# A change to a kernel

A Trainium2 kernel in Tile. Each change is traced through the code before it is run; then its result is given, and at the end why.

## The inputs

From the reference program:

~~~python
kernel_name = 'mk_xattn_seq_d1_seqx_r2_4a6faf'
~~~

The reference program's inputs, by name, type and shape:

~~~text
x: float32 [2, 2048, 512]
ctx_1024: float32 [2, 77, 512]
L0_xattn_enc_in_w: float32 [1536, 512]
L0_xattn_enc_in_b: float32 [1536]
L0_xattn_enc_out_w: float32 [512, 512]
L0_xattn_enc_out_b: float32 [512]
L0_xattn_enc_ff1_w: float32 [2048, 512]
L0_xattn_enc_ff1_b: float32 [2048]
L0_xattn_enc_ff2_w: float32 [512, 2048]
L0_xattn_enc_ff2_b: float32 [512]
L0_xattn_enc_n1_s: float32 [512]
L0_xattn_enc_n1_b: float32 [512]
L0_xattn_enc_n2_s: float32 [512]
L0_xattn_enc_n2_b: float32 [512]
L0_xattn_enc_rel: float32 [256, 16]
L0_xattn_dec_sa_in_w: float32 [1536, 512]
L0_xattn_dec_sa_in_b: float32 [1536]
L0_xattn_dec_sa_out_w: float32 [512, 512]
L0_xattn_dec_sa_out_b: float32 [512]
L0_xattn_dec_ca_in_w: float32 [1536, 512]
L0_xattn_dec_ca_in_b: float32 [1536]
L0_xattn_dec_ca_out_w: float32 [512, 512]
L0_xattn_dec_ca_out_b: float32 [512]
L0_xattn_dec_ff1_w: float32 [2048, 512]
L0_xattn_dec_ff1_b: float32 [2048]
L0_xattn_dec_ff2_w: float32 [512, 2048]
L0_xattn_dec_ff2_b: float32 [512]
L0_xattn_dec_n1_s: float32 [512]
L0_xattn_dec_n1_b: float32 [512]
L0_xattn_dec_n2_s: float32 [512]
L0_xattn_dec_n2_b: float32 [512]
L0_xattn_dec_n3_s: float32 [512]
L0_xattn_dec_n3_b: float32 [512]
L0_xattn_dec_rel_self: float32 [256, 16]
L0_xattn_dec_rel_cross: float32 [256, 16]
~~~

## The kernel

This version passes the check below. Parts that the changes do not touch are left out, as marked.

~~~python
import math
from contextlib import ExitStack
import concourse.bass as bass
import concourse.tile as tile
from concourse import mybir
from concourse.bass import ts
from concourse.masks import make_identity
from concourse._compat import with_exitstack
F32 = mybir.dt.float32
AF = mybir.ActivationFunctionType
ALU = mybir.AluOpType
AX = mybir.AxisListType
PSUM = bass.MemoryType.PSUM
DRAM = bass.MemoryType.DRAM
P = 128
B, T, S, D = 2, 2048, 77, 512
H, HD, DFF = 16, 32, 2048
NC = D // P
NF = DFF // P
HC = P // HD
MB = 512
NMB = T // MB
TB = MB // P
EPS = 1e-6
# ... lines 25 to 31 stand in the diff
    ("dec_n3_s", D), ("dec_n3_b", D),
    ("enc_in_b", 3 * D), ("dec_sa_in_b", 3 * D), ("dec_ca_in_b", 3 * D),
    ("enc_ff1_b", DFF), ("dec_ff1_b", DFF),
]
_COL, NVEC = {}, 0
for _n, _w in _VECS:
    _COL[_n] = NVEC
    NVEC += _w // P
_ROWS = ["enc_bv", "enc_out_b", "enc_ff2_b", "sa_bv", "dec_sa_out_b", "ca_bv", "dec_ca_out_b", "dec_ff2_b"]
LT = 384
RB = 32
NREL = 2 * P - 1
@with_exitstack
def tile_encoder_decoder(ctx: ExitStack, tc: tile.TileContext, ins, out):
    nc = tc.nc
    x, src = ins["x"], ins["ctx_1024"]
    out_rows = out.rearrange("b (m t p) d -> b m p t d", p=P, t=TB)
    x_rows = x.rearrange("b (m t p) d -> b m p t d", p=P, t=TB)
    def wchunk(name, c0, n=D):
        return ins[name][:, c0 : c0 + n].rearrange("(c p) o -> p c o", p=P)
    const = ctx.enter_context(tc.tile_pool(name="const", bufs=1))
    dram = ctx.enter_context(tc.tile_pool(name="dram", bufs=1, space=DRAM))
    ident = const.tile([P, P], F32, name="ident")
    make_identity(nc, ident)
    mhalf = const.tile([P, TB], F32, name="mhalf")
# ... lines 57 to 64 stand in the diff
    def bcast_row(pool, name):
        t = pool.tile([P, D], F32, name=f"row_{name}", tag=f"row_{name}")
        i = _ROWS.index(name)
        nc.sync.dma_start(t, ins["rows"][i : i + 1, :].to_broadcast([P, D]))
        return t
    tz = []
    with tc.tile_pool(name="rel", bufs=1) as rp:
        rel = rp.tile([H, 3, NREL], F32, name="rel")
        nc.sync.dma_start(rel, ins["rel"].rearrange("m h u -> h m u"))
        v = rp.tile([H, 3, LT], F32, name="v")
        nc.vector.memset(v, 0.0)
        for m in range(3):
            nc.vector.tensor_scalar(
                v[:, m, P : P + NREL], rel[:, m, :], rel[:, m, 0:1], None, ALU.subtract
            )
        nc.vector.memset(v[:, 1, 2 * P : LT], NEG)
        for m in range(3):
            z = dram.tile([H, RB + 1, LT], F32, name=f"tz{m}", tag=f"tz{m}")
            nc.sync.dma_start(z[:, :RB, :], v[:, m : m + 1, :].to_broadcast([H, RB, LT]))
            tz.append(z)
    def bias_tile(dst, m, nq, nk, off):
        flat = tz[m].rearrange("h b t -> h (b t)")
        for r0 in range(0, nq, RB):
            n = min(RB, nq - r0)
            o = off - r0
            skew = flat[:, o : o + RB * (LT - 1)].rearrange("h (b u) -> b h u", u=LT - 1)
            nc.sync.dma_start(dst[r0 : r0 + n], skew[:n, :, :nk])
    def layernorm(sb, sm, xs, npart):
        n = len(xs)
        st = sm.tile([P, TB, 6], F32, name="bnst", tag="bnst")
        mv = sm.tile([P, TB, 2], F32, name="bnmv", tag="bnmv")
        for i, xi in enumerate(xs):
            nc.vector.bn_stats(st[:npart, i, :], xi)
            nc.vector.bn_aggr(mv[:npart, i, :], st[:npart, i, :])
        ve = sm.tile([P, TB], F32, name="ve", tag="ve")
        nc.vector.tensor_scalar_add(ve[:npart, :n], mv[:npart, :n, 1], EPS)
        rs = sm.tile([P, TB], F32, name="rstd", tag="rstd")
        nc.gpsimd.tensor_tensor(rs[:npart, :n], ve[:npart, :n], mhalf[:npart, :n], ALU.pow)
        for i, xi in enumerate(xs):
            xn = sb.tile([P, D], F32, name="xn", tag="xn", bufs=2)[:npart]
            nc.vector.tensor_scalar(
                xn, xi, mv[:npart, i, 0:1], rs[:npart, i : i + 1], ALU.subtract, ALU.mult
            )
            yield i, xn
    def transposed(ps, tag, xn, npart, dst, scale=None, bias=None):
        pt = ps.tile([P, NC, P], F32, name="pt_" + tag, tag=tag)
        for c in range(NC):
            nc.tensor.transpose(pt[:, c, :npart], xn[:, ts(c, P)], ident[:npart, :npart])
        if scale is None:
            nc.vector.tensor_copy(dst, pt[:, :, :npart])
            return
        for c in range(NC):
            if c % 2:
                nc.scalar.activation(
                    dst[:, c, :], pt[:, c, :npart], AF.Identity, bias=vec(bias, c), scale=vec(scale, c)
                )
            else:
                nc.vector.tensor_scalar(
                    dst[:, c, :], pt[:, c, :npart], vec(scale, c), vec(bias, c), ALU.mult, ALU.add
                )
    def project(ps, tag, w, xT, n, done, nout=NC):
        for o in range(nout):
            mm = ps.tile([P, MB], F32, name="pr_" + tag, tag=tag)
            for c in range(NC):
                nc.tensor.matmul(
                    mm[:, :n], w[:, c, ts(o, P)], xT[:, c, :n], start=(c == 0), stop=(c == NC - 1)
                )
            done(o, mm[:, :n])
    def rows_of(ps, tag, xT, w, nrow, nch=NC):
        mm = ps.tile([P, D], F32, name="ro_" + tag, tag=tag)
        for c in range(nch):
            nc.tensor.matmul(mm[:nrow, :], xT[:, c, :], w[:, c, :], start=(c == 0), stop=(c == nch - 1))
        return mm[:nrow, :]
    def q_done(dst, name):
        def done(o, mm):
            nc.vector.tensor_scalar(dst[:, o, : mm.shape[1]], mm, vec(name, o), SCALE, ALU.add, ALU.mult)
        return done
    def k_done(dst, name):
        def done(o, mm):
            nc.scalar.activation(dst[:, o, : mm.shape[1]], mm, AF.Identity, bias=vec(name, NC + o))
        return done
    def relu_done(dst, name):
        def done(o, mm, f0=0):
            f = f0 + o
            d = dst[:, f, : mm.shape[1]]
            if f % 2:
                nc.scalar.activation(d, mm, AF.Relu, bias=vec(name, f))
            else:
                nc.vector.tensor_scalar(d, mm, vec(name, f), 0.0, ALU.add, ALU.max)
        return done
    def short_attention(sb, sm, ps, qT, kT, v, nq, bias, dst):
        sc = ps.tile([P, HC, 512], F32, name="sc", tag="sc", bufs=1)
        for g in range(NC):
            for r in range(HC):
                rows = slice(r * HD, (r + 1) * HD)
                nc.tensor.matmul(
                    sc[:nq, r, ts(g, S)], qT[rows, g, :], kT[rows, g, :], start=True, stop=True
                )
        s4 = sc[:nq, :, : NC * S].rearrange("p r (g k) -> p r g k", k=S)
        pr = sb.tile([P, HC, NC, S], F32, name="pr", tag="pr", bufs=2)
        prq = pr[:nq]
        if bias is not None:
            nc.vector.tensor_tensor(prq, s4, bias.rearrange("p (g r) k -> p r g k", r=HC), ALU.add)
            s4 = prq
        mx = sm.tile([P, HC, NC], F32, name="mx4", tag="mx4")
        nc.vector.tensor_reduce(mx[:nq], s4, AX.X, ALU.max)
        wide = [nq, HC, NC, S]
        nc.vector.tensor_tensor(prq, s4, mx[:nq, :, :, None].to_broadcast(wide), ALU.subtract)
        nc.scalar.activation(prq, prq, AF.Exp)
        su = sm.tile([P, HC, NC], F32, name="su4", tag="su4")
        nc.vector.tensor_reduce(su[:nq], prq, AX.X, ALU.add)
        ri = sm.tile([P, HC, NC], F32, name="ri4", tag="ri4")
        nc.vector.reciprocal(ri[:nq], su[:nq])
        nc.gpsimd.tensor_tensor(prq, prq, ri[:nq, :, :, None].to_broadcast(wide), ALU.mult)
        ot = ps.tile([P, NC, P], F32, name="ot", tag="ot", bufs=1)
        for g in range(NC):
            pt = ps.tile([S, HC, P], F32, name="pt", tag="pt", bufs=1)
            for r in range(HC):
                nc.tensor.transpose(pt[:, r, :nq], pr[:nq, r, g, :], ident[:nq, :nq])
            pts = sb.tile([S, HC, P], F32, name="pts", tag="pts", bufs=3)
            if g % 2:
                nc.vector.tensor_copy(pts[:, :, :nq], pt[:, :, :nq])
            else:
                nc.scalar.copy(pts[:, :, :nq], pt[:, :, :nq])
            for r in range(HC):
                h = g * HC + r
                nc.tensor.matmul(
                    ot[r * HD : (r + 1) * HD, g, :nq], v[:, ts(h, HD)], pts[:, r, :nq],
# ... lines 193 to 428 stand in the diff
        tc.tile_pool(name="bsm", bufs=3) as sm,
        tc.tile_pool(name="bps", bufs=2, space=PSUM) as ps,
        tc.manual_schedule(),
    ):
        w_q = bw.tile([P, NC, D], F32, name="w_q")
# ... lines 434 to 439 stand in the diff
            for t, y in enumerate(ys):
                nc.sync.dma_start(y, y1[b][m][:, t, :])
            return ys
        def norm_steps(ys, n, row, tag, nT):
            st = sm.tile([P, TB, 6], F32, name="bnst", tag="bnst")
            mv = sm.tile([P, TB, 2], F32, name="bnmv", tag="bnmv")
            ve = sm.tile([P, TB], F32, name="ve", tag="ve")
            rs = sm.tile([P, TB], F32, name="rstd", tag="rstd")
            for t, y in enumerate(ys):
                nc.vector.bn_stats(st[:, t, :], y)
                nc.vector.bn_aggr(mv[:, t, :], st[:, t, :])
                if t % 2:
                    yield
            nc.vector.tensor_scalar_add(ve, mv[:, :, 1], EPS)
            nc.gpsimd.tensor_tensor(rs, ve, mhalf, ALU.pow)
            yield
            for t, y in enumerate(ys):
                xn = sb.tile([P, D], F32, name="xn", tag="xn", bufs=2)
                nc.vector.tensor_scalar(xn, y, mv[:, t, 0:1], rs[:, t : t + 1], ALU.subtract, ALU.mult)
                nc.gpsimd.tensor_tensor(y, y, row, ALU.add)
                yield
                pt = ps.tile([P, NC, P], F32, name="pt_n", tag=tag)
                for c in range(NC):
                    nc.tensor.transpose(pt[:, c, :], xn[:, ts(c, P)], ident)
                yield
                for c in range(NC):
                    d = nT[:, c, ts(t, P)]
                    sc, bi = vec(f"dec_{n}_s", c), vec(f"dec_{n}_b", c)
                    if c % 2:
                        nc.scalar.activation(d, pt[:, c, :], AF.Identity, bias=bi, scale=sc)
                    else:
                        nc.vector.tensor_scalar(d, pt[:, c, :], sc, bi, ALU.mult, ALU.add)
        def attend_steps(b, i, q, y):
            kT, v = ckT[:, :, ts(b, S)], cv[:, b, :]
            pr = sb.tile([P, HC, NC, S], F32, name="pr", tag="pr", bufs=2)
            mx = sm.tile([P, HC, NC], F32, name="mx4", tag="mx4")
            su = sm.tile([P, HC, NC], F32, name="su4", tag="su4")
            ri = sm.tile([P, HC, NC], F32, name="ri4", tag="ri4")
            for r0 in range(0, HC, 2):
                rr = slice(r0, r0 + 2)
                sc = ps.tile([P, 2, 512], F32, name="sc", tag="sc", bufs=1)
# ... lines 481 to 505 left out
            ot = ps.tile([P, NC, P], F32, name="ot", tag="ot", bufs=1)
# ... lines 507 to 514 left out
                pt = ps.tile([S, HC, P], F32, name="pt", tag="pt", bufs=1)
# ... lines 516 to 520 left out
                pts = sb.tile([S, HC, P], F32, name="pts", tag="pts", bufs=3)
# ... lines 522 to 529 left out
            oT = sb.tile([P, NC, P], F32, name="oT", tag="oT", bufs=2)
# ... lines 531 to 535 left out
        def cross_steps(b, m, ys, nT3):
            nT = sb.tile([P, NC, MB], F32, name="nT", tag="nT", bufs=1)
            yield from norm_steps(ys, "n2", bo, "cm", nT)
            qT = sb.tile([P, NC, MB], F32, name="qT", tag="qT")
            for o in range(NC):
# ... lines 541 to 544 left out
                q_done(qT, "dec_ca_in_b")(o, mm)
            going = []
            todo = [
                attend_steps(b, m * TB + t, qT[:, :, ts(t, P)], ys[t]) for t in range(TB)
            ]
            tick = 0
            while todo or going:
                if todo and tick % 8 == 0:
                    going.append(todo.pop(0))
                going = [g for g in going if next(g, going) is not going]
                tick += 1
                yield
            yield from norm_steps(ys, "n3", b2, "cm", nT3)
        def forward_groups(b, m, ys, nT):
            hT = sb.tile([P, NF, MB], F32, name="hT", tag="hT")
            done = relu_done(hT, "dec_ff1_b")
            for f in range(NF):
                mm = ps.tile([P, MB], F32, name="ff1", tag="mm")
                for c in range(NC):
                    nc.tensor.matmul(mm, w_1[:, c, ts(f, P)], nT[:, c, :], start=(c == 0), stop=(c == NC - 1))
                done(f, mm)
                yield
            for t in range(TB):
                mm = ps.tile([P, D], F32, name="ff2", tag="mm")
                for f in range(NF):
                    nc.tensor.matmul(mm, hT[:, f, ts(t, P)], w_2[:, f, :], start=(f == 0), stop=(f == NF - 1))
                    if f % NC == NC - 1 and f < NF - 1:
                        yield
                nc.vector.tensor_tensor(ys[t], mm, ys[t], ALU.add)
                nc.sync.dma_start(out_rows[b, m, :, t, :], ys[t])
                yield
# ... lines 576 to 581 stand in the diff
            bias_tile(cb[i], 2, P, S, 255 - P * i)
        nc.sync.dma_start(w_o, wchunk("dec_ca_out_wT", 0))
        nc.sync.dma_start(w_1, wchunk("dec_ff1_wT", 0, DFF))
        nc.sync.dma_start(w_2, ins["dec_ff2_wT"].rearrange("(c p) o -> p c o", p=P))
        CROSS, GROUPS = 72, NF + TB * NC
        def new_nT3():
            return sb.tile([P, NC, MB], F32, name="nT3", tag="nT3", bufs=2)
        nT3 = new_nT3()
        for _ in cross_steps(*steps[0], ys, nT3):
            pass
        for n, (b, m) in enumerate(steps):
            cur, nT = ys, nT3
            side = iter(())
            if n + 1 < len(steps):
                ys, nT3 = new_y(*steps[n + 1]), new_nT3()
                side = cross_steps(*steps[n + 1], ys, nT3)
            taken = 0
            for k, _ in enumerate(forward_groups(b, m, cur, nT)):
                while taken < (k + 1) * CROSS // GROUPS:
                    next(side, None)
                    taken += 1
            for _ in side:
                pass
def _laid_out(inputs):
    import numpy as np
    g = {k.removeprefix("L0_xattn_"): np.asarray(v) for k, v in inputs.items()}
    arrays = {"x": g["x"], "ctx_1024": g["ctx_1024"]}
    for n in ("enc_in_w", "enc_out_w", "enc_ff1_w", "enc_ff2_w", "dec_sa_in_w", "dec_sa_out_w",
              "dec_ca_in_w", "dec_ca_out_w", "dec_ff1_w", "dec_ff2_w"):
        arrays[n + "T"] = g[n].T
    arrays["vecs"] = np.concatenate([g[n].reshape(-1, P).T for n, _ in _VECS], axis=1)
    values = {"enc_bv": g["enc_in_b"][2 * D :], "sa_bv": g["dec_sa_in_b"][2 * D :], "ca_bv": g["dec_ca_in_b"][2 * D :]}
# ... lines 614 to 618 left out
def kernel(**inputs):
# ... lines 620 to 622 left out
    arrays, ins = {}, {}
    for name, a in _laid_out(inputs).items():
        arrays[f"in_{name}_dram"] = a
        ins[name] = nc.dram_tensor(
            f"in_{name}_dram", a.shape, mybir.dt.from_np(a.dtype), kind="ExternalInput"
        ).ap()
# ... lines 629 to 633 left out
~~~

## The check

Each version is built for the chip and then run in the instruction-level simulator with its race detector on. The run must end, and the outputs must be finite and agree with the reference within bounds. A version can fail by a data race, a semaphore race, a deadlock, NaN or inf, wrong values, a read of memory that it has not written, or a refusal by the build. The simulator fills memory that was never written with NaN and refuses most reads of bytes that still belong to an earlier tile. Tile gives a tile its slot at its first write; tiles of one tag take their slots in the order in which the code first writes them, while other ready work may be reordered; a deadlock over slots is found when the kernel is built.

## Change 1, to the kernel above

~~~diff
--- before.py
+++ after.py
@@ -25,7 +25,6 @@
 SCALE = 1.0 / math.sqrt(HD)
 NEG = -1e30
 LOWEST = -3.0e38
-GH = 2
 _VECS = [
     ("enc_n1_s", D), ("enc_n1_b", D), ("enc_n2_s", D), ("enc_n2_b", D),
     ("dec_n1_s", D), ("dec_n1_b", D), ("dec_n2_s", D), ("dec_n2_b", D),
@@ -57,8 +56,8 @@
     nc.gpsimd.memset(mhalf, -0.5)
     vecs = const.tile([P, NVEC], F32, name="vecs")
     nc.sync.dma_start(vecs, ins["vecs"])
-    ckT = const.tile([P, NC, B * S], F32, name="ckT")
-    cv = const.tile([S, B, D], F32, name="cv")
+    ckT_d = dram.tile([P, NC, B * S], F32, name="ckT_d")
+    cv_d = dram.tile([S, B, D], F32, name="cv_d")
     def vec(name, i):
         c = _COL[name] + i
         return vecs[:, c : c + 1]
@@ -193,236 +192,401 @@
                     start=True, stop=True,
                 )
         nc.scalar.copy(dst, ot[:, :, :nq])
-    with tc.tile_pool(name="saw", bufs=1) as saw:
-        w_sa = saw.tile([P, NC, 3 * D], F32, name="w_sa")
-        w_sao = saw.tile([P, NC, D], F32, name="w_sao")
-        with (
-            tc.tile_pool(name="ew", bufs=6) as ew,
-            tc.tile_pool(name="esb", bufs=1) as sb,
-            tc.tile_pool(name="esm", bufs=2) as sm,
-            tc.tile_pool(name="eps", bufs=2, space=PSUM) as ps,
-        ):
-            NS = B * S
-            def weight(view):
-                w = ew.tile([P, NC, D], F32, name="w", tag="w")
-                nc.sync.dma_start(w, view)
-                return w
-            e = sb.tile([S, B, D], F32, name="e")
-            nc.sync.dma_start(e, src.rearrange("b s d -> s b d"))
-            wq = weight(wchunk("enc_in_wT", 0))
-            wk = weight(wchunk("enc_in_wT", D))
-            wv = weight(wchunk("enc_in_wT", 2 * D))
-            bv = bcast_row(sb, "enc_bv")
-            bo = bcast_row(sb, "enc_out_b")
-            b2 = bcast_row(sb, "enc_ff2_b")
-            cbv = bcast_row(sb, "ca_bv")
-            eb = sb.tile([S, H, S], F32, name="eb")
-            bias_tile(eb, 0, S, S, 255)
-            def normed(n):
-                nT = sb.tile([P, NC, NS], F32, name="nT", tag="nT", bufs=2)
-                for b, xn in layernorm(sb, sm, [e[:, b, :] for b in range(B)], S):
-                    transposed(ps, "mm", xn, S, nT[:, :, ts(b, S)], f"enc_{n}_s", f"enc_{n}_b")
-                return nT
-            def add_row(row):
-                for b in range(B):
-                    nc.gpsimd.tensor_tensor(e[:, b, :], e[:, b, :], row[:S], ALU.add)
-            def add_back(b, mm):
-                nc.vector.tensor_tensor(e[:, b, :], mm, e[:, b, :], ALU.add)
-            nT = normed("n1")
-            qT = sb.tile([P, NC, NS], F32, name="qT")
-            kT = sb.tile([P, NC, NS], F32, name="kT")
-            project(ps, "mm", wq, nT, NS, q_done(qT, "enc_in_b"))
-            project(ps, "mm", wk, nT, NS, k_done(kT, "enc_in_b"))
-            vv = sb.tile([S, B, D], F32, name="vv")
+    with (
+        tc.tile_pool(name="ew", bufs=6) as ew,
+        tc.tile_pool(name="esb", bufs=1) as sb,
+        tc.tile_pool(name="esm", bufs=2) as sm,
+        tc.tile_pool(name="eps", bufs=2, space=PSUM) as ps,
+    ):
+        NS = B * S
+        def weight(view):
+            w = ew.tile([P, NC, D], F32, name="w", tag="w")
+            nc.sync.dma_start(w, view)
+            return w
+        e = sb.tile([S, B, D], F32, name="e")
+        nc.sync.dma_start(e, src.rearrange("b s d -> s b d"))
+        wq = weight(wchunk("enc_in_wT", 0))
+        wk = weight(wchunk("enc_in_wT", D))
+        wv = weight(wchunk("enc_in_wT", 2 * D))
+        bv = bcast_row(sb, "enc_bv")
+        bo = bcast_row(sb, "enc_out_b")
+        b2 = bcast_row(sb, "enc_ff2_b")
+        cbv = bcast_row(sb, "ca_bv")
+        eb = sb.tile([S, H, S], F32, name="eb")
+        bias_tile(eb, 0, S, S, 255)
+        def normed(n):
+            nT = sb.tile([P, NC, NS], F32, name="nT", tag="nT", bufs=2)
+            for b, xn in layernorm(sb, sm, [e[:, b, :] for b in range(B)], S):
+                transposed(ps, "mm", xn, S, nT[:, :, ts(b, S)], f"enc_{n}_s", f"enc_{n}_b")
+            return nT
+        def add_row(row):
             for b in range(B):
-                mm = rows_of(ps, "mm", nT[:, :, ts(b, S)], wv, S)
-                nc.vector.tensor_tensor(vv[:, b, :], mm, bv[:S], ALU.add)
-            wo = weight(wchunk("enc_out_wT", 0))
-            w1 = [weight(wchunk("enc_ff1_wT", i * D)) for i in range(DFF // D)]
-            add_row(bo)
-            oT = sb.tile([P, NC, NS], F32, name="oT")
+                nc.gpsimd.tensor_tensor(e[:, b, :], e[:, b, :], row[:S], ALU.add)
+        def add_back(b, mm):
+            nc.vector.tensor_tensor(e[:, b, :], mm, e[:, b, :], ALU.add)
+        nT = normed("n1")
+        qT = sb.tile([P, NC, NS], F32, name="qT")
+        kT = sb.tile([P, NC, NS], F32, name="kT")
+        project(ps, "mm", wq, nT, NS, q_done(qT, "enc_in_b"))
+        project(ps, "mm", wk, nT, NS, k_done(kT, "enc_in_b"))
+        vv = sb.tile([S, B, D], F32, name="vv")
+        for b in range(B):
+            mm = rows_of(ps, "mm", nT[:, :, ts(b, S)], wv, S)
+            nc.vector.tensor_tensor(vv[:, b, :], mm, bv[:S], ALU.add)
+        wo = weight(wchunk("enc_out_wT", 0))
+        w1 = [weight(wchunk("enc_ff1_wT", i * D)) for i in range(DFF // D)]
+        add_row(bo)
+        oT = sb.tile([P, NC, NS], F32, name="oT")
+        for b in range(B):
+            short_attention(
+                sb, sm, ps, qT[:, :, ts(b, S)], kT[:, :, ts(b, S)], vv[:, b, :], S, eb, oT[:, :, ts(b, S)]
+            )
+            add_back(b, rows_of(ps, "mm", oT[:, :, ts(b, S)], wo, S))
+        nT = normed("n2")
+        add_row(b2)
+        hT = sb.tile([P, NF, NS], F32, name="hT")
+        done = relu_done(hT, "enc_ff1_b")
+        for i, w in enumerate(w1):
+            project(ps, "mm", w, nT, NS, lambda o, mm, i=i: done(o, mm, i * NC))
+        w2 = [
+            weight(ins["enc_ff2_wT"][i * D : (i + 1) * D, :].rearrange("(c p) o -> p c o", p=P))
+            for i in range(DFF // D)
+        ]
+        mms = [ps.tile([P, D], F32, name=f"ff2_{b}", tag="mm") for b in range(B)]
+        for i, w in enumerate(w2):
             for b in range(B):
-                short_attention(
-                    sb, sm, ps, qT[:, :, ts(b, S)], kT[:, :, ts(b, S)], vv[:, b, :], S, eb, oT[:, :, ts(b, S)]
+                for c in range(NC):
+                    nc.tensor.matmul(
+                        mms[b][:S, :], hT[:, i * NC + c, ts(b, S)], w[:, c, :],
+                        start=(i == 0 and c == 0), stop=(i == len(w2) - 1 and c == NC - 1),
+                    )
+        for b in range(B):
+            add_back(b, mms[b][:S, :])
+        wk = weight(wchunk("dec_ca_in_wT", D))
+        wv = weight(wchunk("dec_ca_in_wT", 2 * D))
+        mT = sb.tile([P, NC, NS], F32, name="mT")
+        ckT = sb.tile([P, NC, NS], F32, name="ckT")
+        cv = sb.tile([S, B, D], F32, name="cv")
+        for b in range(B):
+            transposed(ps, "mm", e[:, b, :], S, mT[:, :, ts(b, S)])
+        project(ps, "mm", wk, mT, NS, k_done(ckT, "dec_ca_in_b"))
+        for b in range(B):
+            mm = rows_of(ps, "mm", mT[:, :, ts(b, S)], wv, S)
+            nc.vector.tensor_tensor(cv[:, b, :], mm, cbv[:S], ALU.add)
+        nc.sync.dma_start(ckT_d, ckT)
+        nc.sync.dma_start(cv_d, cv)
+    y1 = [
+        [dram.tile([P, TB, D], F32, name=f"y1_{b}_{m}", tag=f"y1_{b}_{m}") for m in range(NMB)]
+        for b in range(B)
+    ]
+    with (
+        tc.tile_pool(name="ac", bufs=1) as ac,
+        tc.tile_pool(name="asb", bufs=1) as sb,
+        tc.tile_pool(name="asm", bufs=3) as sm,
+        tc.tile_pool(name="aps", bufs=1, space=PSUM) as ps,
+        tc.manual_schedule(),
+    ):
+        kT = ac.tile([P, NC, T], F32, name="kT")
+        vv = ac.tile([P, T // P, D], F32, name="vv")
+        bv = bcast_row(ac, "sa_bv")
+        bo = bcast_row(ac, "dec_sa_out_b")
+        heads = ac.tile([H, NC, P], F32, name="heads")
+        nc.gpsimd.memset(heads, 1.0)
+        flat = heads.rearrange("h g c -> h (g c)")
+        nc.gpsimd.affine_select(
+            out=flat, in_=flat, compare_op=ALU.is_ge, fill=0.0, base=0,
+            pattern=[[1, D]], channel_multiplier=-HD,
+        )
+        nc.gpsimd.affine_select(
+            out=flat, in_=flat, compare_op=ALU.is_ge, fill=0.0, base=HD - 1,
+            pattern=[[-1, D]], channel_multiplier=HD,
+        )
+        def bank():
+            return ps.tile([P, 512], F32, name="s", tag="s", bufs=7)
+        def rows4(r):
+            return slice(r * HD, (r + 1) * HD)
+        nTs, qTs, ots, sums_of = {}, {}, {}, {}
+        wbig, xs, xr = {}, {}, {}
+        def small_w(c0):
+            w = sb.tile([P, NC, P], F32, name="wqk", tag="wqk", bufs=3)
+            nc.sync.dma_start(w, wchunk("dec_sa_in_wT", c0, P))
+            return w
+        def big_w(kind, b, m):
+            if wbig.get("is") != (kind, b, m):
+                w = sb.tile([P, NC, D], F32, name="wbig", tag="wbig")
+                nc.sync.dma_start(
+                    w, wchunk("dec_sa_in_wT", 2 * D) if kind == "v" else wchunk("dec_sa_out_wT", 0)
                 )
-                add_back(b, rows_of(ps, "mm", oT[:, :, ts(b, S)], wo, S))
-            nT = normed("n2")
-            add_row(b2)
-            hT = sb.tile([P, NF, NS], F32, name="hT")
-            done = relu_done(hT, "enc_ff1_b")
-            for i, w in enumerate(w1):
-                project(ps, "mm", w, nT, NS, lambda o, mm, i=i: done(o, mm, i * NC))
-            w2 = [
-                weight(ins["enc_ff2_wT"][i * D : (i + 1) * D, :].rearrange("(c p) o -> p c o", p=P))
-                for i in range(DFF // D)
-            ]
-            mms = [ps.tile([P, D], F32, name=f"ff2_{b}", tag="mm") for b in range(B)]
-            for i, w in enumerate(w2):
-                for b in range(B):
-                    for c in range(NC):
-                        nc.tensor.matmul(
-                            mms[b][:S, :], hT[:, i * NC + c, ts(b, S)], w[:, c, :],
-                            start=(i == 0 and c == 0), stop=(i == len(w2) - 1 and c == NC - 1),
-                        )
-            for b in range(B):
-                add_back(b, mms[b][:S, :])
-            wk = weight(wchunk("dec_ca_in_wT", D))
-            wv = weight(wchunk("dec_ca_in_wT", 2 * D))
-            nc.sync.dma_start(w_sa, wchunk("dec_sa_in_wT", 0, 3 * D))
-            nc.sync.dma_start(w_sao, wchunk("dec_sa_out_wT", 0))
-            mT = sb.tile([P, NC, NS], F32, name="mT")
-            for b in range(B):
-                transposed(ps, "mm", e[:, b, :], S, mT[:, :, ts(b, S)])
-            project(ps, "mm", wk, mT, NS, k_done(ckT, "dec_ca_in_b"))
-            for b in range(B):
-                mm = rows_of(ps, "mm", mT[:, :, ts(b, S)], wv, S)
-                nc.vector.tensor_tensor(cv[:, b, :], mm, cbv[:S], ALU.add)
-        y1 = [
-            [dram.tile([P, TB, D], F32, name=f"y1_{b}_{m}", tag=f"y1_{b}_{m}") for m in range(NMB)]
-            for b in range(B)
-        ]
-        with (
-            tc.tile_pool(name="ac", bufs=1) as ac,
-            tc.tile_pool(name="asb", bufs=1) as sb,
-            tc.tile_pool(name="asm", bufs=2) as sm,
-            tc.tile_pool(name="aps", bufs=4, space=PSUM) as ps,
-        ):
-            bias = ac.tile([P, H, 2 * P], F32, name="bias")
-            bias_tile(bias, 1, P, 2 * P, 127)
-            bv = bcast_row(ac, "sa_bv")
-            bo = bcast_row(ac, "dec_sa_out_b")
-            heads = ac.tile([H, NC, P], F32, name="heads")
-            nc.gpsimd.memset(heads, 1.0)
-            flat = heads.rearrange("h g c -> h (g c)")
-            nc.gpsimd.affine_select(
-                out=flat, in_=flat, compare_op=ALU.is_ge, fill=0.0, base=0,
-                pattern=[[1, D]], channel_multiplier=-HD,
-            )
-            nc.gpsimd.affine_select(
-                out=flat, in_=flat, compare_op=ALU.is_ge, fill=0.0, base=HD - 1,
-                pattern=[[-1, D]], channel_multiplier=HD,
-            )
-            kT = ac.tile([P, NC, T], F32, name="kT")
-            vv = ac.tile([P, T // P, D], F32, name="vv")
-            def new_x(b, m):
-                xts = [sb.tile([P, D], F32, name="xt", tag="xt", bufs=6) for _ in range(TB)]
-                for t, xt in enumerate(xts):
-                    nc.sync.dma_start(xt, x_rows[b, m, :, t, :])
-                return xts
-            def qkv(m, xts):
-                nT = sb.tile([P, NC, MB], F32, name="nT", tag="nT")
-                for t, xn in layernorm(sb, sm, xts, P):
-                    transposed(ps, "s", xn, P, nT[:, :, ts(t, P)], "dec_n1_s", "dec_n1_b")
-                    nc.gpsimd.tensor_tensor(xts[t], xts[t], bo, ALU.add)
-                qT = sb.tile([P, NC, MB], F32, name="qT", tag="qT")
-                project(ps, "s", w_sa[:, :, 0:D], nT, MB, q_done(qT, "dec_sa_in_b"))
-                project(ps, "s", w_sa[:, :, D : 2 * D], nT, MB, k_done(kT[:, :, ts(m, MB)], "dec_sa_in_b"))
-                for t in range(TB):
-                    mm = rows_of(ps, "s", nT[:, :, ts(t, P)], w_sa[:, :, 2 * D : 3 * D], P)
-                    nc.vector.tensor_tensor(vv[:, m * TB + t, :], mm, bv, ALU.add)
-                return qT
-            def scores(qT, i, h0, sums):
-                qc = ts(i % TB, P)
-                near = max(0, i - 1) * P
-                width = (i + 1) * P
-                pieces = [(near, width - near)] + [(k, min(512, near - k)) for k in range(0, near, 512)]
-                prs = [sb.tile([P, T], F32, name="p", tag="p", bufs=5) for _ in range(GH)]
-                mx = sm.tile([P, GH, 8], F32, name="mx", tag="mx")
-                for n, (k0, kn) in enumerate(pieces):
-                    for j in range(GH):
-                        h = h0 + j
-                        rows = slice((h % HC) * HD, (h % HC + 1) * HD)
-                        s = ps.tile([P, 512], F32, name="s", tag="s")
-                        nc.tensor.matmul(
-                            s[:, :kn], qT[rows, h // HC, qc], kT[rows, h // HC, k0 : k0 + kn],
-                            start=True, stop=True,
-                        )
-                        top = mx[:, j, n : n + 1]
-                        if n == 0:
-                            nc.vector.tensor_tensor_reduce(
-                                prs[j][:, k0 : k0 + kn], s[:, :kn], bias[:, h, 2 * P - kn : 2 * P],
-                                1.0, LOWEST, ALU.add, ALU.max, accum_out=top,
-                            )
-                        else:
-                            nc.vector.tensor_scalar(
-                                prs[j][:, k0 : k0 + kn], s[:, :kn], 1.0, None, ALU.mult, ALU.max,
-                                accum_out=top,
-                            )
-                nm = sm.tile([P, GH], F32, name="nm", tag="nm")
-                nc.vector.tensor_reduce(nm, mx[:, :, : len(pieces)], AX.X, ALU.max, negate=True)
-                for j in range(GH):
+                wbig["is"], wbig["w"] = (kind, b, m), w
+            return wbig["w"]
+        def q_job(b, m, g):
+            def run(w):
+                mm = bank()
+                for c in range(NC):
+                    nc.tensor.matmul(mm, w[:, c, :], nTs[b, m][:, c, :], start=(c == 0), stop=(c == NC - 1))
+                q = sb.tile([P, MB], F32, name="q", tag="q", bufs=3)
+                nc.vector.tensor_scalar(q, mm, vec("dec_sa_in_b", g), SCALE, ALU.add, ALU.mult)
+                qTs[b, m, g] = q
+            return lambda: small_w(g * P), run
+        def k_job(b, m, g):
+            def run(w):
+                mm = bank()
+                for c in range(NC):
+                    nc.tensor.matmul(mm, w[:, c, :], nTs[b, m][:, c, :], start=(c == 0), stop=(c == NC - 1))
+                nc.scalar.activation(
+                    kT[:, g, ts(m, MB)], mm, AF.Identity, bias=vec("dec_sa_in_b", NC + g)
+                )
+            return lambda: small_w(D + g * P), run
+        def v_job(b, m, t):
+            def run(w):
+                mm = bank()
+                for c in range(NC):
+                    nc.tensor.matmul(
+                        mm, nTs[b, m][:, c, ts(t, P)], w[:, c, :], start=(c == 0), stop=(c == NC - 1)
+                    )
+                nc.vector.tensor_tensor(vv[:, m * TB + t, :], mm, bv, ALU.add)
+            return lambda: big_w("v", b, m), run
+        def out_job(b, m, t):
+            def load():
+                x1 = sb.tile([P, D], F32, name="xr", tag="xr", bufs=1)
+                nc.sync.dma_start(x1, x_rows[b, m, :, t, :])
+                return big_w("o", b, m), x1
+            def run(loaded):
+                w, x1 = loaded
+                nc.gpsimd.tensor_tensor(x1, x1, bo, ALU.add)
+                mm = bank()
+                for c in range(NC):
+                    nc.tensor.matmul(
+                        mm, ots[b, m, c][:, ts(t, P)], w[:, c, :], start=(c == 0), stop=(c == NC - 1)
+                    )
+                nc.vector.tensor_tensor(x1, mm, x1, ALU.add)
+                nc.sync.dma_start(y1[b][m][:, t, :], x1)
+            return load, run
+        def norm_load(b, m, t):
+            x1 = sb.tile([P, D], F32, name="xt", tag="xt", bufs=2)
+            nc.sync.dma_start(x1, x_rows[b, m, :, t, :])
+            xs[b, m, t] = x1
+        def norm_stats(b, m, t):
+            x1 = xs[b, m, t]
+            st = sm.tile([P, 6], F32, name="bnst", tag="bnst")
+            mv = sm.tile([P, 2], F32, name="bnmv", tag="bnmv")
+            nc.vector.bn_stats(st, x1)
+            nc.vector.bn_aggr(mv, st)
+            rs = sm.tile([P, 2], F32, name="rstd", tag="rstd")
+            nc.vector.tensor_scalar_add(rs[:, 0:1], mv[:, 1:2], EPS)
+            nc.gpsimd.tensor_tensor(rs[:, 1:2], rs[:, 0:1], mhalf[:, 0:1], ALU.pow)
+            xs[b, m, t] = x1, mv, rs
+        def norm_turn(b, m, t):
+            x1, mv, rs = xs.pop((b, m, t))
+            if t == 0:
+                nTs[b, m] = sb.tile([P, NC, MB], F32, name="nT", tag="nT")
+            nT = nTs[b, m]
+            xn = sb.tile([P, D], F32, name="xn", tag="xn")
+            nc.vector.tensor_scalar(xn, x1, mv[:, 0:1], rs[:, 1:2], ALU.subtract, ALU.mult)
+            pt = bank()
+            for c in range(NC):
+                nc.tensor.transpose(pt[:, ts(c, P)], xn[:, ts(c, P)], ident)
+            for c in range(NC):
+                d = nT[:, c, ts(t, P)]
+                sc, bi = vec("dec_n1_s", c), vec("dec_n1_b", c)
+                if c % 2:
+                    nc.scalar.activation(d, pt[:, ts(c, P)], AF.Identity, bias=bi, scale=sc)
+                else:
+                    nc.vector.tensor_scalar(d, pt[:, ts(c, P)], sc, bi, ALU.mult, ALU.add)
+        def pieces(i):
+            n = i + 1
+            if n % 4 == 1 and n > 1:
+                sizes = [4] * ((n - 5) // 4) + [3, 2]
+            else:
+                sizes = [4] * (n // 4) + ([n % 4] if n % 4 else [])
+            out, k0 = [], 0
+            for s in sizes:
+                out.append((k0, s))
+                k0 += s
+            return out
+        units = [(b, m, g, t) for b in range(B) for m in range(NMB) for g in range(NC) for t in range(TB)]
+        parts = [pieces(m * TB + t) for b, m, g, t in units]
+        state = {}
+        biases = {}
+        def load_bias(b, m, g):
+            bi = sb.tile([P, HC, 2 * P], F32, name="bias", tag="bias", bufs=2)
+            flat = tz[1].rearrange("h b t -> h (b t)")[g * HC : (g + 1) * HC]
+            for r0 in range(0, P, RB):
+                o = P - 1 - r0
+                skew = flat[:, o : o + RB * (LT - 1)].rearrange("h (b u) -> b h u", u=LT - 1)
+                nc.sync.dma_start(bi[r0 : r0 + RB], skew[:, :, : 2 * P])
+            biases[b, m, g] = bi
+        def scores(n, j):
+            b, m, g, t = units[n]
+            i = m * TB + t
+            if j == 0:
+                st = state[n] = {
+                    "p": [sb.tile([P, T], F32, name="p", tag="p", bufs=8) for _ in range(HC)],
+                    "mx": sm.tile([P, HC, 8], F32, name="mx", tag="mx"),
+                    "nm": sm.tile([P, HC], F32, name="nm", tag="nm"),
+                    "col": 0,
+                }
+                if t == 0:
+                    sums_of[b, m, g] = sm.tile([P, TB, HC], F32, name="sums", tag="sums")
+            st = state[n]
+            k0, kn = parts[n][j]
+            last = j == len(parts[n]) - 1
+            q = qTs[b, m, g]
+            banks = [bank() for _ in range(HC)]
+            for r in range(HC):
+                nc.tensor.matmul(
+                    banks[r][:, : kn * P], q[rows4(r), ts(t, P)], kT[rows4(r), g, k0 * P : (k0 + kn) * P],
+                    start=True, stop=True,
+                )
+            far = max(0, kn - 2) if last else kn
+            col = st["col"]
+            for r in range(HC):
+                p, s, c = st["p"][r], banks[r], col
+                if far:
+                    nc.vector.tensor_scalar(
+                        p[:, k0 * P : (k0 + far) * P], s[:, : far * P], 1.0, None, ALU.mult, ALU.max,
+                        accum_out=st["mx"][:, r, c : c + 1],
+                    )
+                    c += 1
+                if last:
+                    w = (kn - far) * P
+                    nc.vector.tensor_tensor_reduce(
+                        p[:, (i + 1) * P - w : (i + 1) * P], s[:, far * P : kn * P],
+                        biases[b, m, g][:, r, 2 * P - w :], 1.0, LOWEST, ALU.add, ALU.max,
+                        accum_out=st["mx"][:, r, c : c + 1],
+                    )
+                    c += 1
+                    nm = st["nm"][:, r : r + 1]
+                    nc.vector.tensor_reduce(nm, st["mx"][:, r, :c], AX.X, ALU.max, negate=True)
                     nc.scalar.activation(
-                        prs[j][:, :width], prs[j][:, :width], AF.Exp, bias=nm[:, j : j + 1],
-                        accum_out=sums[:, h0 + j : h0 + j + 1],
+                        p[:, : (i + 1) * P], p[:, : (i + 1) * P], AF.Exp, bias=nm,
+                        accum_out=sums_of[b, m, g][:, t, r : r + 1],
                     )
-                return prs
-            evacuated = [0]
-            def values(prs, i, h0, ot):
-                nb = i + 1
-                for k0 in range(0, nb, 2):
-                    kb = min(2, nb - k0)
-                    pt = ps.tile([P, 2, GH, P], F32, name="pt", tag="pt", bufs=2)
-                    for k in range(kb):
-                        for j in range(GH):
-                            nc.tensor.transpose(pt[:, k, j, :], prs[j][:, ts(k0 + k, P)], ident)
-                    pts = sb.tile([P, 2, GH, P], F32, name="pts", tag="pts", bufs=3)
-                    if evacuated[0] % 2:
-                        nc.vector.tensor_copy(pts[:, :kb], pt[:, :kb])
+            st["col"] = c
+        def turn(n, j):
+            k0, kn = parts[n][j]
+            p = state[n]["p"]
+            pn = len(parts[n])
+            got = {}
+            if j == 0:
+                order = [[(r, k) for k in range(kn)] for r in range(HC)]
+            else:
+                order = [[(r, k) for r in range(HC)] for k in range(kn)]
+            for o, group in enumerate(order):
+                pt = bank()
+                pts = sb.tile([P, HC, P], F32, name="pts", tag="pts", bufs=6)
+                for x, (r, k) in enumerate(group):
+                    nc.tensor.transpose(pt[:, ts(x, P)], p[r][:, ts(k0 + k, P)], ident)
+                    got[r, k] = pts[:, x, :]
+                w = len(group) * P
+                if j == pn - 1 and (pn > 1 or o % 2):
+                    nc.vector.tensor_copy(pts[:, : len(group), :], pt[:, :w])
+                else:
+                    nc.scalar.copy(pts[:, : len(group), :], pt[:, :w])
+            state[n]["pts"] = got
+        def values(n, j):
+            b, m, g, t = units[n]
+            k0, kn = parts[n][j]
+            if t == 0 and j == 0:
+                state["ot"] = ps.tile([P, TB, P], F32, name="ot", tag="ot", bufs=1)
+            ot = state["ot"]
+            nb = m * TB + t + 1
+            got = state[n]["pts"]
+            for k in range(kn):
+                for r in range(HC):
+                    nc.tensor.matmul(
+                        ot[rows4(r), t, :], vv[:, k0 + k, ts(g * HC + r, HD)], got[r, k],
+                        start=(k0 + k == 0), stop=(k0 + k == nb - 1),
+                    )
+            if t == TB - 1 and j == len(parts[n]) - 1:
+                o = sb.tile([P, TB * P], F32, name="oT", tag="oT", bufs=6)
+                nc.scalar.copy(o, ot)
+                ots[b, m, g] = o
+        def divide(b, m, g):
+            ri = sm.tile([P, TB * HC], F32, name="ri", tag="ri", bufs=2)
+            nc.vector.reciprocal(ri, sums_of[b, m, g])
+            yield
+            rt = bank()
+            nc.tensor.transpose(rt[: TB * HC, :P], ri, ident)
+            riT = sm.tile([TB * HC, P], F32, name="riT", tag="riT", bufs=1)
+            nc.vector.tensor_copy(riT, rt[: TB * HC, :P])
+            yield
+            rb = bank()
+            for t in range(TB):
+                nc.tensor.matmul(rb[:, ts(t, P)], heads[:, t, :], riT, start=True, stop=True)
+            nc.vector.tensor_tensor(ots[b, m, g], rb, ots[b, m, g], ALU.mult)
+        blocks = [(b, m) for b in range(B) for m in range(NMB)]
+        NU = NC * TB
+        jobs = {n: [] for n in range(-1, len(units) + NU)}
+        light = {n: [] for n in range(-1, len(units) + NU)}
+        for x, (b, m) in enumerate(blocks):
+            u = x * NU
+            first = m == 0
+            jobs[u if first else max(u - 3, -1)].append(v_job(b, m, 0))
+            jobs[u + 1 if first else u - 2].append(v_job(b, m, 1))
+            jobs[u + 1].append(v_job(b, m, 2))
+            jobs[u + 2].append(v_job(b, m, 3))
+            jobs[max(u - 5, -1)].append(q_job(b, m, 0))
+            jobs[max(u - 4, -1)].append(k_job(b, m, 0))
+            jobs[max(u - 1, -1)].append(q_job(b, m, 1))
+            jobs[u].append(k_job(b, m, 1))
+            for g, at in ((2, 3), (3, 5)):
+                jobs[u + at].append(q_job(b, m, g))
+                jobs[u + at + 1].append(k_job(b, m, g))
+            for t in range(TB):
+                jobs[u + NU + 7 + t].append(out_job(b, m, t))
+                if x:
+                    light[u - NU + 5 + t].append(lambda b=b, m=m, t=t: norm_load(b, m, t))
+                    light[u - NU + 6 + t].append(lambda b=b, m=m, t=t: norm_stats(b, m, t))
+                    light[u - NU + 7 + t].append(lambda b=b, m=m, t=t: norm_turn(b, m, t))
+            for g in range(NC):
+                d = divide(b, m, g)
+                for k in range(3):
+                    light[u + g * TB + TB + k].append(lambda d=d: next(d, None))
+                at = u + g * TB - 3
+                light[max(at, -1)].append(lambda b=b, m=m, g=g: load_bias(b, m, g))
+        for t in range(TB):
+            norm_load(0, 0, t)
+            norm_stats(0, 0, t)
+            norm_turn(0, 0, t)
+        queue = [job for n in sorted(jobs) for job in jobs[n]]
+        loaded = []
+        def load_next():
+            if len(loaded) < len(queue):
+                loaded.append(queue[len(loaded)][0]())
+        load_next()
+        load_next()
+        ran = [0]
+        def slot(n):
+            for f in light[n]:
+                f()
+            for _, run in jobs[n]:
+                run(loaded[ran[0]])
+                ran[0] += 1
+                load_next()
+        slot(-1)
+        for j in range(len(parts[0])):
+            scores(0, j)
+        scores(1, 0)
+        end = len(units)
+        for n in range(end):
+            slot(n)
+            pn = len(parts[n])
+            for j in range(pn):
+                turn(n, j)
+                if n + 1 < end:
+                    nx = len(parts[n + 1])
+                    if j < pn - 1:
+                        if j + 1 < nx:
+                            scores(n + 1, j + 1)
                     else:
-                        nc.scalar.copy(pts[:, :kb], pt[:, :kb])
-                    evacuated[0] += 1
-                    for k in range(kb):
-                        for j in range(GH):
-                            h = h0 + j
-                            r = h % HC
-                            nc.tensor.matmul(
-                                ot[r * HD : (r + 1) * HD, h // HC, :],
-                                vv[:, k0 + k, ts(h, HD)], pts[:, k, j, :],
-                                start=(k0 + k == 0), stop=(k0 + k == nb - 1),
-                            )
-            def finish(b, i, xt, ot, sums):
-                ri = sm.tile([P, H], F32, name="ri", tag="ri")
-                nc.vector.reciprocal(ri, sums)
-                rt = ps.tile([P, 512], F32, name="rt", tag="s")
-                nc.tensor.matmul(rt[:H, :P], ri, ident, start=True, stop=True)
-                riT = sm.tile([H, P], F32, name="riT", tag="riT")
-                nc.vector.tensor_copy(riT, rt[:H, :P])
-                rb = ps.tile([P, NC, P], F32, name="rb", tag="s")
-                for g in range(NC):
-                    nc.tensor.matmul(rb[:, g, :], heads[:, g, :], riT, start=True, stop=True)
-                oT = sb.tile([P, NC, P], F32, name="oT", tag="oT")
-                nc.scalar.copy(oT, rb)
-                nc.vector.tensor_tensor(oT, ot, oT, ALU.mult)
-                mm = rows_of(ps, "s", oT, w_sao, P)
-                t = i % TB
-                nc.vector.tensor_tensor(xt, mm, xt, ALU.add)
-                nc.sync.dma_start(y1[b][i // TB][:, t, :], xt)
-            steps = [(b, m) for b in range(B) for m in range(NMB)]
-            xts = new_x(*steps[0])
-            last = None
-            ended = None
-            for n, (b, m) in enumerate(steps):
-                cur = xts
-                qT = qkv(m, cur)
-                if n + 1 < len(steps):
-                    xts = new_x(*steps[n + 1])
-                for t in range(TB):
-                    i = m * TB + t
-                    sums = sm.tile([P, H], F32, name="sums", tag="sums")
-                    ot = ps.tile([P, NC, P], F32, name="ot", tag="ot", bufs=2)
-                    for h0 in range(0, H, GH):
-                        prs = scores(qT, i, h0, sums)
-                        if last is not None:
-                            values(*last)
-                        last = (prs, i, h0, ot)
-                        if ended is not None and h0 == GH:
-                            finish(*ended)
-                            ended = None
-                    ended = (b, i, cur[t], ot, sums)
-                if m == NMB - 1:
-                    values(*last)
-                    finish(*ended)
-                    last = ended = None
+                        for k in range(pn, nx):
+                            scores(n + 1, k)
+                        if n + 2 < end:
+                            scores(n + 2, 0)
+                values(n, j)
+        for n in range(end, end + NU):
+            slot(n)
     with (
         tc.tile_pool(name="bw", bufs=1) as bw,
         tc.tile_pool(name="bsb", bufs=1) as sb,
@@ -434,6 +598,8 @@
         w_o = bw.tile([P, NC, D], F32, name="w_o")
         w_1 = bw.tile([P, NC, DFF], F32, name="w_1")
         w_2 = bw.tile([P, NF, D], F32, name="w_2")
+        ckT = bw.tile([P, NC, B * S], F32, name="ckT")
+        cv = bw.tile([S, B, D], F32, name="cv")
         cb = [bw.tile([P, H, S], F32, name=f"cb{i}") for i in range(2)]
         def new_y(b, m):
             ys = [sb.tile([P, D], F32, name="y", tag="y", bufs=8) for _ in range(TB)]
@@ -576,6 +742,8 @@
         steps = [(b, m) for b in range(B) for m in range(NMB)]
         ys = new_y(*steps[0])
         nc.sync.dma_start(w_q, wchunk("dec_ca_in_wT", 0))
+        nc.sync.dma_start(ckT, ckT_d)
+        nc.sync.dma_start(cv, cv_d)
         bo = bcast_row(bw, "dec_ca_out_b")
         b2 = bcast_row(bw, "dec_ff2_b")
         for i in range(2):
~~~

### Trace

1. Hunks in order.
 - Constants: `GH = 2` goes.
 - Const pool: `ckT`, `cv` become DRAM tiles `ckT_d`, `cv_d`.
 - Encoder: dedented, weights `w_sa`, `w_sao` dropped; `ckT`, `cv` are now tiles of pool `esb`, stored to DRAM at the end.
 - Self-attention: rewritten under `tc.manual_schedule()`, with PSUM tags `s` (7) and `ot` (1), SBUF tags `wqk`, `wbig`, `q`, `p`, `pts`, `oT`, `bias`, `xt`, `xr`, `xn`, `nT`, and job tables.
 - Cross phase: `ckT`, `cv` in pool `bw`, loaded from DRAM.

2. Names. `GH` was used only in the removed `scores`, `values` and `finish`. `ckT` and `cv` in `attend_steps` resolve at call time to the function's last binding, the `bw` tiles, loaded before the first `cross_steps`. `flat` at function level is read only by the two `affine_select` calls; `load_bias` has its own. `ps`, `sb`, `sm` rebind in the next `with`, after all closures here have run. `pieces` has a local `out`, which does not touch the parameter. `LOWEST` remains in use.

3. PSUM in the attention phase: `bank()` is [128,512] F32, 2 KiB, 7 slots; `ot` is [128,4,128] F32, 2 KiB, 1 slot. Total 8 banks, which fits exactly.

4. SBUF of the attention phase, bytes per partition. `ac`: kT 4·2048·4 = 32768; vv 16·512·4 = 32768; bv and bo 4096; heads 2048: 71680. `asb`: wqk 3·2048 = 6144; wbig 8192; q 3·2048 = 6144; xr 2048; xt 4096; nT 8192; xn 2048; bias 2·4096 = 8192; p 8·8192 = 65536; pts 6·2048 = 12288; oT 6·2048 = 12288: 135168. Sum 206848. `asm`: bnst 24, bnmv 8, rstd 8, mx 128, nm 16, sums 64, times 3; ri 64 times 2; riT 512. If small tiles are padded to 32 bytes: 3·(32+32+32+128+32+64) = 960, plus 128, plus 512 = 1600. Sum 208448. `const`: ident 512; mhalf 16, padded 32; vecs NVEC·4. The printed vectors: norm lists carry 5 pairs of 4 columns = 40, three in-biases of 12 = 36, two ff biases of 16 = 32; 108 columns, 432 bytes, padded 448. Sum 209440. The limit is about 208 KiB = 212992. The margin is about 3,400 bytes, so it fits.

5. Cross phase space: `bw` grows by ckT 4·154·4 = 2464 and cv 2·512·4 = 4096, while `const` lost the same 6560. Neutral. In the encoder phase, `esb` gains what `const` lost, and the large `saw` weights are gone.

6. Job keys. The highest key is u + NU + 7 + t at x = 7: 112+16+7+3 = 138, below len(units)+NU = 144. light: u + 12 + 4 + 2 = 130. The lowest is -1 through `max`. For x ≥ 1, `u-2`, `u-NU+5` are positive; with `first` at x = 4, u = 64. All keys exist, and every slot from -1 to 143 runs.

7. Does each unit find its q and k? Block 0: slot -1 holds q0, k0, q1; `scores(0)` and `scores(1,0)` follow. Slot 0 holds v0 then k1; slot 1 holds v1, v2; slot 2 v3; slot 3 q2; slot 4 k2; slot 5 q3; slot 6 k3. Unit n+2 begins during loop n: unit 4 (g=1) scores at loop 2, k1 ran at slot 0; unit 8 at loop 6, k2 at slot 4; unit 12 at loop 10, k3 at slot 6. Block x: q0 at u-5, k0 at u-4, unit u starts at loop u-2. Unit u+4 starts at u+2, k1 at u. All precede.

8. Does a new block overwrite kT or vv while the old is live? Within a batch, blocks write new column ranges. At x = 4 (u=64), k0 runs at slot 60 and rewrites kT[:,0,0:512] while group 0 of batch 0 last scored at unit 51: closed. k1 at slot 64 rewrites group 1 after units 52–55. v jobs for `first` start at slot 64: v0 at 64, after `values(63)` at loop 63; `values(64)` reads vv rows 0 only. v1, v2 at 65, v3 at 66. Unit 65 needs rows 0–1, 66 needs 0–2, 67 needs 0–3: met. For x not first, v0 at u-3 and v1 at u-2 write new rows.

9. Norm order. nT has one slot. For x = 1: norm_turn t runs at slots 7..10, `light` before `jobs`. The last reader of the old nT: k3 of block 0 at slot 6. New nT is first written at slot 7. q0 of block 1 at u-5 = 11, after turn 3 at 10. Met. v jobs read the old nT by slot 2. `nTs` keeps old keys, but they are not read again.

10. `xt` with 2 slots: load t at slot u-11+t, stats at +1, turn at +2. At one slot, entries were appended by t: at slot 7, the list order is turn 0 (t=0), stats 1, load 2. Turn 0 precedes load 2 in code order, so slot release precedes reuse. The opening loop does each t fully.

11. Weight queue. Two loads ahead: `load_next` is called with `len(loaded)` 2, and each run loads the next. The order of `queue` follows sorted keys and list order, the same as running. wqk has 3 slots, with at most 2 ahead plus the one just used. wbig has 1 slot: does a preload of a new kind block behind a job of the old kind? The write of a new wbig waits for the old kind's readers, which come earlier in queue order unless kinds interleave. Block x ≥ 1 non-first: v0 at u-3, v1 at u-2, v2 u+1, v3 u+2; out of block x-1 at u+7..u+10. For x+1: v0 at u+13. No interleave inside those. At x=4: v 64–66, out of block 3 at 71–74. Block 7 out at 135–138. But a preload ahead returns a tile whose readers are queued later; the DMA of the new kind can be issued while an earlier job of the old kind is yet to be traced.

12. Test that: while job a runs, `loaded` reaches two ahead. Block 0's queue is q0, k0, q1, v0, k1, v1, v2, v3, q2, k2, q3, k3, then q0(1) at 11, k0(1) at 12, v0(1) at 13, v1(1) at 14, q1(1) at 15, k1(1) at 16, v2, v3 at 17, 18. The v list and the out list are separated by q2, k2, q3, k3 at u+3..u+6; then out at u+7..u+10, then q0, k0 of the next at u+11, u+12, then v0. After out 3 runs, q0 and k0 are loaded and v0 not yet: `load_next` follows `run`, so the load of v0 is issued after q0 runs. Before the first out, v3 has run long ago. The first v and last out are never within two of each other across kinds. At x=4, out(3) at 71–74 comes after v3(4) at 66: same spacing; but before it, q0(4) at 59, k0 at 60, q1 at 63, and out(2) at 55–58, closed. xr has one slot: while out 0 runs, out 1's x1 has already been preloaded.

13. That needs closing. The queue is ..., q3, k3, out0, out1, out2, out3. Initially 2 are loaded; during run of job i, items up to i+1 are loaded (two loaded, ran 0; run 0, then load item 2). So before k3 runs, out0 is loaded; after k3 runs, out1 is loaded: its `dma_start(x1)` writes the second xr tile, while out0's readers (`gpsimd.tensor_tensor`, vector add, store) are traced later. With `bufs=1`, the second xr tile's first write needs the slot of out0's x1, whose release depends on accessors later in code. Under `tc.manual_schedule()` order is as written; the load is on the SP queue. Does out0's run use the SP queue? Yes: `nc.sync.dma_start(y1[b][m][:, t, :], x1)` is issued on `nc.sync` after the waiting load. The load of out1 waits for out0's store, which stands behind it on the same queue.

14. Check the count again. `load_next()` twice before `slot(-1)`: loaded = items 0, 1. In `slot`: `run(loaded[0])`, then load item 2. So after item i runs, item i+2 is loaded. After k3 (item i) runs, item i+2 = out1 loads; out0 = i+1 has not run. Block 0's out0 key is 23, out1 24, and between them? Block 1 (u=16): u+7 = 23 is its own free range; q2 19, k2 20, q3 21, k3 22. Block 2 (u=32): earliest is q0 at 27. So out0 and out1 are adjacent in the queue, and out1 loads after k3 at slot 22, before out0 runs at slot 23. The suspicion stands: two live xr tiles on one slot.

15. Other places briefly. `p` has 8 slots, 4 per unit: `scores(n+2, 0)` comes at the last j of loop n, after `turn(n, last)`, so unit n's tiles are done. `oT` 6: four of the old block plus those of the new; out3 of block x runs at slot u+26, while oT of the new group 2 is made at unit u+27. Seventh allocation at unit u+16+11 needs slot of the first: released after out3 at slot u+26. Closed. `heads[:, t, :]` selects rows 4t+r of riT, matching `ri` laid out (t, r). The engine operands are legal: gpsimd touches SBUF only, and each `tensor_tensor_reduce` has one PSUM input. The `ckT_d` round trip is tracked by Tile on DRAM tiles.

16. Forecast: the first fault is the wait of out1's `xr` load for a release that only later code brings, certain on every schedule since first writes go in code order. A build that allocates slots in that order finds no free slot and reports a deadlock. Remaining places closed.

Verdict before the run: it deadlocks (chance of passing: 6 in 100).

### Result

The version deadlocked.

~~~text
DeadlockException: Deadlock detected!
Tile xr_2810 (needed by I-2811, InstDMACopy from kernel.py::352) is waiting for a slot of tag 'xr' (without tag= or offset=, a tile's tag is its name) of pool 'asb' (bufs=1); all of that tag's slots are held by xr_2677.
Tile s_3200 (needed by I-3204, InstMatmult from kernel.py::437) is waiting for a slot of tag 's' (without tag= or offset=, a tile's tag is its name) of pool 'aps' (bufs=7); all of that tag's slots are held by s_3114, s_3147, s_3148, s_3149, s_3150, s_3180, s_3187.
If the tiles on a line above must be live at the same time, raise bufs= for their tag or give some of them another tag.
  line 798, in kernel: with tile.TileContext(nc) as tc:
~~~

## Trying a fix

Steps 13 and 14 found it: `xr_2810`, out1's load at line 352, awaits `xr_2677`; the `s` line likely follows. Loading two ahead needs two `xr` slots. Likewise `out0(7)` loads `wbig` before `out3(6)` reads the old; keying by `kind` shares that weight.

~~~diff
--- before.py
+++ after.py
@@ -313,10 +313,10 @@
             return w
         def big_w(kind, b, m):
-            if wbig.get("is") != (kind, b, m):
+            if wbig.get("is") != kind:
                 w = sb.tile([P, NC, D], F32, name="wbig", tag="wbig")
                 nc.sync.dma_start(
                     w, wchunk("dec_sa_in_wT", 2 * D) if kind == "v" else wchunk("dec_sa_out_wT", 0)
                 )
-                wbig["is"], wbig["w"] = (kind, b, m), w
+                wbig["is"], wbig["w"] = kind, w
             return wbig["w"]
         def q_job(b, m, g):
@@ -349,5 +349,5 @@
         def out_job(b, m, t):
             def load():
-                x1 = sb.tile([P, D], F32, name="xr", tag="xr", bufs=1)
+                x1 = sb.tile([P, D], F32, name="xr", tag="xr", bufs=2)
                 nc.sync.dma_start(x1, x_rows[b, m, :, t, :])
                 return big_w("o", b, m), x1
~~~

With two slots, out1's load no longer waits for out0's store, and out2's load comes after that store in code order. The second slot adds 2048 bytes: 209440 becomes 211488, under about 208 KiB, a margin of about 1,300 that rests on the trace's padding. Sharing `wbig` within a kind is sound because its source ignores `b` and `m`. The `s` line should vanish with the stalled add. A value fault or race hidden by the build's refusal is the remaining risk. Chance of passing: 83 in 100.

The patched version passed the check.

The pass confirms that the second `xr` slot fits and that tag `s` needs no more banks; the patched version was not run on a chip. It cures the fault and keeps the prefetch, for 2048 bytes. "Likewise" overstates `wbig`: that load waits for `out3(6)`'s matmuls, which need nothing behind it on `nc.sync`. No run tested that hunk alone; it drops two reloads, for `v` of block 1 and `o` of block 7.

## Why change 1 failed

A tile's slot is freed only by its last access. A wait for that slot is a cycle when the freeing access stands behind the waiting load on the same in-order queue, as a store on `nc.sync` does here; a release on another queue that needs neither the load nor anything behind it only delays it. Slots go by first write, as the check's text states. Before the change the residual was added into `xt`, with six slots. There too `new_x` wrote eight tiles before the first one's store in code order, but that phase was not under `tc.manual_schedule()`, so a ready store could go ahead of a waiting load.

On a chip. The build stops while the instructions are being ordered, so no program exists and nothing reaches a chip.

The trace in hindsight. The forecast was right, and steps 13 and 14 decided it. One detail of step 2 is false: `finish` did not use `GH`, while the removed main loop did (`range(0, H, GH)` and `h0 == GH`); all of those uses go with the change, so nothing follows from it. Steps 11 and 12 compared `wbig` loads across kinds and passed over the adjacent out jobs of blocks 6 and 7, where a new key asks for a new tile; that wait closes no cycle. The trace did not foresee the reported wait on tag `s`; the patched version keeps that tag unchanged, which fits a knock-on effect. The pass also bears out that the margin of step 4 holds a further 2048 bytes, since the build accepted the second `xr` slot.

To carry over. When a change prefetches operands through a job queue, count for each tag how many tiles are written before the first one's last access in code order, and compare that with `bufs`. Where the schedule keeps code order, as under `tc.manual_schedule()` here, check too whether the access that releases the slot stands behind the blocked load on the same queue, or needs the load itself or something behind it; otherwise the wait only delays.
